# Second query half split between the Scalar and Vector engines, its low part moved to the Pool engine, and the value, validity and context-key steps re-placed in the attention loop

A Trainium2 kernel in raw Bass, reviewed for correctness before it was run.

## The reference

~~~python
import numpy as np
import jax
import jax.numpy as jnp
def _softmax(x, axis=-1):
    return jax.nn.softmax(x, axis=axis)
def _gelu(x):
    return jax.nn.gelu(x, approximate=True)
def _silu(x):
    return jax.nn.silu(x)
def _sigmoid(x):
    return jax.nn.sigmoid(x)
def _layernorm(x, axis=-1, eps=1e-05):
    m = jnp.mean(x, axis=axis, keepdims=True)
    v = jnp.var(x, axis=axis, keepdims=True)
    return (x - m) / jnp.sqrt(v + eps)
def _scatter_add(tgt, idx, src, axis=0):
    return tgt.at[idx].add(src)
def _segment_sum(src, seg, n):
    return jax.ops.segment_sum(src, seg, n)
kernel_name = 'mk_decoder_preln_d1_seqx_r8_ec0aa5'
def setup_inputs(seed: int=0):
    np.random.seed(seed)
    _w = jnp.asarray
    def _rec_inputs():
        import jax
        import jax.numpy as jnp
        _rk = jax.random.key(seed)
        x = -0.000125 + 0.9999 * jax.random.normal(jax.random.fold_in(_rk, 1), (2, 256, 256), jnp.float32)
        _lenS = 256 - jax.random.randint(jax.random.fold_in(_rk, 7), (2,), 0, max(1, 256 // 4) + 1, jnp.int32)
        _lenS2 = 512 - jax.random.randint(jax.random.fold_in(_rk, 8), (2,), 0, max(1, 512 // 4) + 1, jnp.int32)
        _ctx_2048P = jax.random.normal(jax.random.fold_in(_rk, 11), (2, 16, 256), jnp.float32)
        _ctx_2048c = jax.random.dirichlet(jax.random.fold_in(_rk, 511), 0.3 * jnp.ones((16,), jnp.float32), (2, 512))
        _ctx_2048t = jnp.einsum('bsk,bkd->bsd', _ctx_2048c, _ctx_2048P)
        _ctx_2048t = _ctx_2048t * jax.lax.rsqrt(jnp.mean(jnp.square(_ctx_2048t)) + 1e-12) * 0.953939
        ctx_2048 = -0.000514642 + 1.00011 * (_ctx_2048t + 0.3 * jax.random.normal(jax.random.fold_in(_rk, 611), (2, 512, 256), jnp.float32))
        _validS = jnp.arange(256)[None, :] < _lenS[:, None]
        _validS2 = jnp.arange(512)[None, :] < _lenS2[:, None]
        _causal = jnp.tril(jnp.ones((256, 256), dtype=bool))
        mask_BxS2_bk0 = jnp.logical_not(jnp.broadcast_to(_validS2[:, :], (2, 512)))
        return (x, ctx_2048, mask_BxS2_bk0)
    x, ctx_2048, mask_BxS2_bk0 = _rec_inputs()
    def _L0_attn_setup():
        import jax, jax.numpy as jnp
        import numpy as np
        N_HEADS = 16
        key = jax.random.key(seed)
        ks = jax.random.split(key, 9)
        B, S, D = (2, 256, 256)
        s = 0.02
        return {'X': jax.random.normal(ks[0], (B, S, D), jnp.float32), 'Wq': jax.random.normal(ks[1], (D, D), jnp.float32) * s, 'bq': jax.random.normal(ks[2], (D,), jnp.float32) * s, 'Wk': jax.random.normal(ks[3], (D, D), jnp.float32) * s, 'bk': jax.random.normal(ks[4], (D,), jnp.float32) * s, 'Wv': jax.random.normal(ks[5], (D, D), jnp.float32) * s, 'bv': jax.random.normal(ks[6], (D,), jnp.float32) * s, 'Wo': jax.random.normal(ks[7], (D, D), jnp.float32) * s, 'bo': jax.random.normal(ks[8], (D,), jnp.float32) * s}
    _L0_attn_all = _L0_attn_setup()
    _L0_attn_in = {k: v for k, v in _L0_attn_all.items() if k in ('Wq', 'bq', 'Wk', 'bk', 'Wv', 'bv', 'Wo', 'bo')}
    del _L0_attn_all
    def _L0_xattn_setup():
        import jax, jax.numpy as jnp
        import numpy as np
        key = jax.random.key(seed)
        k1, k2, k3 = jax.random.split(key, 3)
        B, S, D, M = (8, 256, 256, 128)
        hidden_states = jax.random.normal(k1, (B, S, D), dtype=jnp.float32)
        memory_tokens = jax.random.normal(k2, (B, M, D), dtype=jnp.float32)
        memory_mask = jax.random.randint(k3, (B, M), 0, 2).astype(jnp.bool_)
        return {'hidden_states': hidden_states, 'memory_tokens': memory_tokens, 'memory_mask': memory_mask}
    _L0_xattn_all = _L0_xattn_setup()
    _L0_xattn_in = {k: v for k, v in _L0_xattn_all.items() if k in ()}
    del _L0_xattn_all
    def _L0_ffn_setup():
        import jax, jax.numpy as jnp
        import numpy as np
        ALPHA = 1.702
        LIMIT = 7.0
        TOP_K = 4
        B, S, H = (1, 128, 256)
        E, D = (16, 256)
        key = jax.random.key(seed)
        ks = jax.random.split(key, 7)
        s = 0.02
        return {'hidden_states': jax.random.normal(ks[0], (B, S, H), dtype=jnp.float32), 'router_weight': jax.random.normal(ks[1], (E, H), dtype=jnp.float32) * s, 'router_bias': jax.random.normal(ks[2], (E,), dtype=jnp.float32) * s, 'gate_up_proj': jax.random.normal(ks[3], (E, H, 2 * D), dtype=jnp.float32) * s, 'gate_up_proj_bias': jax.random.normal(ks[4], (E, 2 * D), dtype=jnp.float32) * s, 'down_proj': jax.random.normal(ks[5], (E, D, H), dtype=jnp.float32) * s, 'down_proj_bias': jax.random.normal(ks[6], (E, H), dtype=jnp.float32) * s}
    _L0_ffn_all = _L0_ffn_setup()
    _L0_ffn_in = {k: v for k, v in _L0_ffn_all.items() if k in ('router_weight', 'router_bias', 'gate_up_proj', 'gate_up_proj_bias', 'down_proj', 'down_proj_bias')}
    del _L0_ffn_all
    return {'x': x, 'ctx_2048': ctx_2048, 'mask_BxS2_bk0': mask_BxS2_bk0, 'L0_attn_Wq': _L0_attn_in['Wq'], 'L0_attn_bq': _L0_attn_in['bq'], 'L0_attn_Wk': _L0_attn_in['Wk'], 'L0_attn_bk': _L0_attn_in['bk'], 'L0_attn_Wv': _L0_attn_in['Wv'], 'L0_attn_bv': _L0_attn_in['bv'], 'L0_attn_Wo': _L0_attn_in['Wo'], 'L0_attn_bo': _L0_attn_in['bo'], 'L0_ffn_router_weight': _L0_ffn_in['router_weight'], 'L0_ffn_router_bias': _L0_ffn_in['router_bias'], 'L0_ffn_gate_up_proj': _L0_ffn_in['gate_up_proj'], 'L0_ffn_gate_up_proj_bias': _L0_ffn_in['gate_up_proj_bias'], 'L0_ffn_down_proj': _L0_ffn_in['down_proj'], 'L0_ffn_down_proj_bias': _L0_ffn_in['down_proj_bias']}
def reference(x, ctx_2048, mask_BxS2_bk0, L0_attn_Wq, L0_attn_bq, L0_attn_Wk, L0_attn_bk, L0_attn_Wv, L0_attn_bv, L0_attn_Wo, L0_attn_bo, L0_ffn_router_weight, L0_ffn_router_bias, L0_ffn_gate_up_proj, L0_ffn_gate_up_proj_bias, L0_ffn_down_proj, L0_ffn_down_proj_bias):
    import jax
    import jax.numpy as jnp
    def _L0_attn_ref(X, Wq, bq, Wk, bk, Wv, bv, Wo, bo):
        import jax, jax.numpy as jnp
        import numpy as np
        N_HEADS = 16
        B, S, D = X.shape
        H = N_HEADS
        d_head = D // H
        scale = jnp.asarray(1.0 / np.sqrt(np.sqrt(d_head)), X.dtype)
        Q = (X @ Wq.T + bq).reshape(B, S, H, d_head) * scale
        K = (X @ Wk.T + bk).reshape(B, S, H, d_head) * scale
        V = (X @ Wv.T + bv).reshape(B, S, H, d_head)
        scores = jnp.einsum('bqhd,bkhd->bhqk', Q, K)
        causal = jnp.tril(jnp.ones((S, S), bool))
        scores = jnp.where(causal[None, None], scores, -jnp.inf)
        attn = jax.nn.softmax(scores.astype(jnp.float32), axis=-1).astype(X.dtype)
        out = jnp.einsum('bhqk,bkhd->bqhd', attn, V).reshape(B, S, D)
        return out @ Wo.T + bo
    def _L0_xattn_ref(hidden_states, memory_tokens, memory_mask):
        import jax, jax.numpy as jnp
        import numpy as np
        B, S, D = hidden_states.shape
        scale = 1.0 / jnp.sqrt(jnp.asarray(D, hidden_states.dtype))
        scores = jnp.einsum('bsd,bmd->bsm', hidden_states, memory_tokens) * scale
        neg_inf = jnp.asarray(-1e+30, scores.dtype)
        scores = jnp.where(memory_mask[:, None, :], scores, neg_inf)
        attn = jax.nn.softmax(scores, axis=-1)
        readout = jnp.einsum('bsm,bmd->bsd', attn, memory_tokens)
        valid_b = jnp.any(memory_mask, axis=-1)
        out = jnp.where(valid_b[:, None, None], readout, jnp.zeros_like(readout))
        return out
    def _L0_ffn_ref(hidden_states, router_weight, router_bias, gate_up_proj, gate_up_proj_bias, down_proj, down_proj_bias):
        import jax, jax.numpy as jnp
        import numpy as np
        ALPHA = 1.702
        LIMIT = 7.0
        TOP_K = 4
        B, S, H = (1, 128, 256)
        E, D = (16, 256)
        batch, seq, hdim = hidden_states.shape
        x = hidden_states.reshape(-1, hdim)
        T = x.shape[0]
        logits = x @ router_weight.T + router_bias
        top_val, top_idx = jax.lax.top_k(logits, TOP_K)
        top_val = jax.nn.softmax(top_val, axis=-1)
        router_scores = jnp.zeros_like(logits).at[jnp.arange(T)[:, None], top_idx].set(top_val)
        gate_up = jnp.einsum('th,ehd->etd', x, gate_up_proj) + gate_up_proj_bias[:, None, :]
        gate = gate_up[..., ::2]
        up = gate_up[..., 1::2]
        gate = jnp.minimum(gate, LIMIT)
        up = jnp.clip(up, -LIMIT, LIMIT)
        glu = gate * jax.nn.sigmoid(gate * ALPHA)
        out = jnp.einsum('etd,edh->eth', (up + 1.0) * glu, down_proj) + down_proj_bias[:, None, :]
        out = out * router_scores.T[:, :, None]
        out = out.sum(axis=0)
        return out.reshape(batch, seq, hdim)
    x = x + _L0_attn_ref(_layernorm(x, axis=-1), L0_attn_Wq, L0_attn_bq, L0_attn_Wk, L0_attn_bk, L0_attn_Wv, L0_attn_bv, L0_attn_Wo, L0_attn_bo)
    x = x + _L0_xattn_ref(_layernorm(x, axis=-1), ctx_2048, mask_BxS2_bk0)
    x = x + _L0_ffn_ref(_layernorm(x, axis=-1), L0_ffn_router_weight, L0_ffn_router_bias, L0_ffn_gate_up_proj, L0_ffn_gate_up_proj_bias, L0_ffn_down_proj, L0_ffn_down_proj_bias)
    return x
_drawn_inputs = setup_inputs
def setup_inputs(seed=0):
    import zlib
    import numpy as np
    out = dict(_drawn_inputs(seed))
    spreads = {}
    factors = {'L0_attn_Wq': 8.0,
     'L0_attn_bq': 8.0,
     'L0_attn_Wk': 8.0,
     'L0_attn_bk': 64.0,
     'L0_attn_Wv': 3.89,
     'L0_attn_bv': 8.0,
     'L0_attn_Wo': 3.657,
     'L0_attn_bo': 3.177,
     'L0_ffn_router_bias': 8.0,
     'L0_ffn_gate_up_proj_bias': 43.906,
     'L0_ffn_down_proj_bias': 6.436,
     'L0_ffn_gate_up_proj': 3.075,
     'L0_ffn_down_proj': 2.695}
    for name, (base, spread) in spreads.items():
        noise = np.random.default_rng([zlib.crc32(name.encode()), seed]).standard_normal(out[name].shape)
        drawn = base * np.exp(spread * noise) if base else spread * noise
        out[name] = jnp.asarray(drawn.astype(out[name].dtype))
    for name, factor in factors.items():
        out[name] = (out[name] * factor).astype(out[name].dtype)
    return out
~~~

## The kernel before

This version passed the check below.

Parts that the change does not touch are left out, as marked.

~~~python
import math
from contextlib import ExitStack
import concourse.bass as bass
from concourse import mybir
F32 = mybir.dt.float32
F32R = mybir.dt.float32r
BF16 = mybir.dt.bfloat16
U8 = mybir.dt.uint8
ALU = mybir.AluOpType
ACT = mybir.ActivationFunctionType
AX = mybir.AxisListType
P = 128
B, S, D = 2, 256, 256
M = 512
H, DH = 16, 16
E, F = 16, 256
TOP_K = 4
T = B * S
NC = T // P
QC = S // P
KD = D // P
KM = M // P
HG = 4
NG = H // HG
G8 = P // DH
BLK = 3
HP = 32
EPS = 1e-5
ALPHA, LIMIT = 1.702, 7.0
GLU_MAX = LIMIT / (1.0 + math.exp(-ALPHA * LIMIT))
NEG = -1e30
HUGE = 3e38
GU = 2 * F * KD
DW = D * KD
ROWS3 = 2 * 32 + E
def decoder_layer(nc, x_d, ctx_d, ctxT_d, wqkv_d, wo_d, params_d, rows_d, mask_d, dbias_d, we_d, out_d):
    ctx = ExitStack()
    with ctx:
        def sb(name, shape, dt=F32):
            return ctx.enter_context(nc.sbuf_tensor(name, shape, dt))
        def sem(name):
            return ctx.enter_context(nc.semaphore(name))
        PS = ctx.enter_context(nc.psum_tensor("PS", [P, 8, 512], F32))
        first_use = ExitStack()
        x = first_use.enter_context(nc.sbuf_tensor("x", [P, NC, D], F32))
        ctxT = first_use.enter_context(nc.sbuf_tensor("ctxT", [P, B * KD, M], F32))
        wqkv = first_use.enter_context(nc.sbuf_tensor("wqkv", [P, 3, KD, D], F32))
# ... lines 48 to 59 left out
        dbias3 = sb("dbias3", [ROWS3, D], F32R)
        low_rows = sb("low_rows", [ROWS3, 1])
        raw_g = [sb(f"raw_g{i}", [P, GU]) for i in range(2)]
        raw_w = [sb(f"raw_w{i}", [P, DW]) for i in range(2)]
        bq, bk = params[:, 0:2], params[:, 2:4]
        gub = params[:, 4:4 + 4 * E].rearrange("p (e g m) -> p e g m", e=E, g=2)
        routerT = params[:, 4 + 4 * E:].rearrange("p (k e) -> p k e", k=KD)
        bv_b, bo_b, rb_b = rows[:, 0:D], rows[:, D:2 * D], rows[:, 2 * D:]
        ident = sb("ident", [P, P])
        causal = sb("causal", [P, BLK * P])
        headmask = sb("headmask", [P, G8])
        parity = sb("parity", [P, 2])
        warm = sb("warm", [P, 512], BF16)
        half = sb("half", [P, NC])
        eps = sb("eps", [P, 1])
        lnv = sb("lnv", [P, NC])
        ones_f = sb("ones_f", [P, E])
        xb = sb("xb", [P, NC, D])
        xn = sb("xn", [P, NC, D])
        wqkv_high, wqkv_low = (sb(n, [P, 3, KD, D], F32R) for n in ("wqkv_high", "wqkv_low"))
        kT = sb("kT", [P, KD, T])
        qpar = sb("qpar", [P, KD, 2, T])
        vp = sb("vp", [P, NC, H, HP])
        pr = sb("pr", [P, 2, 2, BLK * P])
        pt = sb("pt", [P, 2, HG, BLK, P])
# ... lines 85 to 125 left out
        XH = sb("XH", [P, KD, T], F32R)
        XL = sb("XL", [P, KD, T], F32R)
# ... lines 128 to 131 left out
        HH = [sb(f"HH{i}", [P, KD, T], F32R) for i in range(2)]
        HL = [sb(f"HL{i}", [P, KD, T], F32R) for i in range(2)]
        bup1 = sb("bup1", [P, E, 2])
        kh, kl = ([X[0][:, m, :] for m in range(KD)] for X in (HH, HL))
        qh, ql = ([X[1][:, m, :].rearrange("p (r b q) -> p r b q", r=2, b=B) for m in range(KD)] for X in (HH, HL))
        q2 = [qpar[:, m, :, :].rearrange("p r (b c q) -> p r b c q", b=B, c=QC)[:, :, :, QC - 1, :] for m in range(KD)]
        keys_flat = qpar[:, :, :, :].rearrange("p k r t -> p (k r t)")
        pt_flat = pt[:, :, :, :, :].rearrange("p s h c q -> p (s h c q)")
        xp = [keys_flat[:, i * M:(i + 1) * M] for i in range(2)]
# ... lines 141 to 143 left out
        acc = x3
        qkv_in = [sem(f"w{n}_in") for n in "qkv"]
        x_in = [sem(f"x_in{c}") for c in range(NC)]
        param_in, row_in, ctx_in, ctxT_in, wo_in, mask_in, dbias_in = (
            sem(n) for n in ("param_in", "row_in", "ctx_in", "ctxT_in", "wo_in", "mask_in", "dbias_in"))
        raw_g_in = [sem(f"raw_g_in{i}") for i in range(2)]
        raw_w_in = [sem(f"raw_w_in{i}") for i in range(2)]
        const_step, xb_done, ident_done, warm_done = (sem(n) for n in ("const_step", "xb_done", "ident_done", "warm_done"))
        dve_step = sem("dve_step")
        bn_done, stat_done, rstd_done, xn_done = sem("bn_done"), sem("stat_done"), sem("rstd_done"), sem("xn_done")
        lnT_done = sem("lnT_done")
        eps_done, ln_done = sem("eps_done"), sem("ln_done")
        tH_done, tL_done = sem("tH_done"), sem("tL_done")
        wqkv_high_done, wqkv_low_done = ([sem(f"w{n}_{part}_done") for n in "qkv"] for part in ("high", "low"))
        attT_done = [sem(f"attT_done{b}") for b in range(B)]
        q_ps, k_ps, v_ps = sem("q_ps"), sem("k_ps"), sem("v_ps")
        q_done, k_done, v_done = sem("q_done"), sem("k_done"), sem("v_done")
        parity_done, mask_done, causal_done = sem("parity_done"), sem("mask_done"), sem("causal_done")
        sc_done, max_done, exp_done, pT_done = sem("sc_done"), sem("max_done"), sem("exp_done"), sem("pT_done")
        pt_done = [sem(f"pt_done{j}") for j in range(2)]
        av_done, o_done = sem("av_done"), sem("o_done")
        back_done, att_done, proj_done = (sem(n) for n in ("back_done", "att_done", "proj_done"))
        pen_done, valid_done = sem("pen_done"), sem("valid_done")
        router_high, router_low = sem("router_high"), sem("router_low")
        cth_done, ctl_done = sem("cth_done"), sem("ctl_done")
# ... lines 169 to 171 left out
        xh_done, xl_done = sem("xh_done"), sem("xl_done")
        kh_done, kl_done, qh_done, ql_done = (sem(n) for n in ("kh_done", "kl_done", "qh_done", "ql_done"))
        logit_ps, dlog_done, elog_done, score_done = sem("logit_ps"), sem("dlog_done"), sem("elog_done"), sem("score_done")
        scoreT_ps, scoreT_done, dbias_ps = sem("scoreT_ps"), sem("scoreT_done"), sem("dbias_ps")
# ... lines 176 to 181 left out
        XS_BANK, XT_BANK, XV_BANK = (7, 2, 4, 5), (3, 4, 6, 3), (1, 2, 4, 5)
        NV = 2 * B * NG
        Q_BANK = (2, 7)
        TAIL = 2 * NG + 3
# ... lines 186 to 189 left out
        LAST = E - 1
        LAST_BANK = (6, 6, 7, 0)
        PARTS = [(b, m) for b in range(B) for m in range(KD)]
# ... lines 193 to 203 left out
        def _(sp):
            for c in (0, 2):
                sp.dma_start(x[:, c, :], xv[:, c, :]).then_inc(x_in[c], 16)
            for j in (1, 0, 2):
                sp.dma_start(wqkv[:, j], wqkv_d[:, j]).then_inc(qkv_in[j], 16)
            sp.dma_start(rows[:, :], rows_d.rearrange("(a n) -> a n", a=1).to_broadcast([P, 2 * D + E])).then_inc(row_in, 16)
            for e in range(2):
                sp.dma_start(raw_g[e][:, :], we_d[e, :, 0:GU]).then_inc(raw_g_in[e], 16)
# ... lines 212 to 231 left out
        def _(pool):
            step = [0]
            def link(ins):
                step[0] += 1
                ins.then_inc(const_step, 1)
                pool.wait_ge(const_step, step[0])
            g = nc.gpsimd
            g.memset(warm[:, :], 0.0).then_inc(warm_done, 1)
# ... lines 240 to 251 left out
                g.affine_select(out=causal[:, cols], in_=causal[:, cols], compare_op=ALU.is_ge, fill=-NEG, base=0,
                                pattern=[[-1, P]], channel_multiplier=1).then_inc(causal_done, 1)
            g.memset(ones_f[:, :], 1.0)
            g.memset(vp[:, :, :, DH:HP], 1.0)
            g.memset(dbias[:, :], 0.0).then_inc(dbias_zero, 1)
            link(g.memset(low_rows[:, :], -1.0))
            link(g.memset(low_rows[0:64, :], 0.0))
            g.memset(score3[:, :, :], 0.0).then_inc(score3_zero, 1)
            def rstds(n):
                chunks = slice((n - 1) % B * QC, (n - 1) % B * QC + QC)
                pool.wait_ge(stat_done, n + 2)
                g.tensor_tensor(rstd[:, chunks], ve[:, chunks], half[:, chunks], ALU.pow).then_inc(rstd_done, 1)
            def add_output_bias():
                pool.wait_ge(row_in, 16)
                for c in range(NC):
                    pool.wait_ge(x_in[c], 16)
                    i = g.tensor_tensor(xb[:, c, :], x[:, c, :], bo_b, ALU.add)
                i.then_inc(xb_done, 1)
            def low_projection(j):
                pool.wait_ge(wqkv_high_done[j], 1)
                g.tensor_tensor(wqkv_low[:, j, :, :], wqkv[:, j, :, :], wqkv_high[:, j, :, :].bitcast(F32), ALU.subtract
                                ).then_inc(wqkv_low_done[j], 1)
            low_projection(1)
            pool.wait_ge(qkv_in[0], 16)
            g.tensor_copy(wqkv_high[:, 0, :, :], wqkv[:, 0, :, :]).then_inc(wqkv_high_done[0], 1)
            low_projection(0)
            low_projection(2)
            def low_gate_up(e, slot):
                wait(pool, whg_done, e + 1)
                wait(pool, gu_done, (e - 1) * 4)
                g.tensor_tensor(WLg[slot][:, :, :, :].rearrange("p k g f -> p (k g f)"), raw_g[slot][:, :],
                                WHg[slot][:, :, :, :].rearrange("p k g f -> p (k g f)").bitcast(F32), ALU.subtract
                                ).then_inc(wlg_done, 1)
            def low_down(e, slot):
                wait(pool, whd_done, e + 1)
                wait(pool, y_done, (e - 1) * 2)
                g.tensor_tensor(WLd[slot][:, :, :].rearrange("p k d -> p (k d)"), raw_w[slot][:, :],
                                WHd[slot][:, :, :].rearrange("p k d -> p (k d)").bitcast(F32), ALU.subtract
                                ).then_inc(wld_done, 1)
            def low_keys(m):
                pool.wait_ge(kh_done, m + 1)
                g.tensor_tensor(kl[m], kT[:, m, :], kh[m].bitcast(F32), ALU.subtract).then_inc(kl_done, 1)
            def masks():
                def linked(ins):
                    step[0] += 1
                    ins.then_inc(const_step, 1)
                    pool.wait_ge(const_step, step[0])
                pool.wait_ge(mask_in, 16)
                linked(g.tensor_copy(pen[:, :], mask8[:, :]))
                pool.wait_ge(valid_done, B)
                for b in range(B):
                    g.tensor_scalar(pen[:, b * M:(b + 1) * M], pen[:, b * M:(b + 1) * M], valid[:, b:b + 1], -NEG,
                                    ALU.subtract, ALU.mult).then_inc(pen_done, 1)
            def split_router():
                pool.wait_ge(param_in, 16)
                g.tensor_copy(rth, routerT).then_inc(router_high, 1)
                pool.wait_ge(router_high, 1)
                g.tensor_tensor(rtl, routerT, rth.bitcast(F32), ALU.subtract).then_inc(router_low, 1)
            def split_keys(b):
                pool.wait_ge(ctxT_in, 16)
                if b == 1:
                    pool.wait_ge(v_ps, NC)
                raw = ctxT[:, b * KD:(b + 1) * KD, :]
                g.tensor_copy(cth[b], raw).then_inc(cth_done, 1)
                pool.wait_ge(cth_done, b + 1)
                g.tensor_tensor(ctl[b], raw, cth[b].bitcast(F32), ALU.subtract).then_inc(ctl_done, 1)
            def high_gate_up(e):
                pool.wait_ge(raw_g_in[e], 16)
                g.tensor_copy(WHg[e][:, :, :, :].rearrange("p k g f -> p (k g f)"), raw_g[e][:, :]).then_inc(whg_done, 1)
            def high_down(e):
                pool.wait_ge(raw_w_in[e], 16)
                g.tensor_copy(WHd[e][:, :, :].rearrange("p k d -> p (k d)"), raw_w[e][:, :]).then_inc(whd_done, 1)
            low_keys(0)
            add_output_bias()
            low_keys(1)
            high_gate_up(0)
            low_gate_up(0, 0)
            high_down(0)
            low_down(0, 0)
            high_gate_up(1)
            low_gate_up(1, 1)
            split_router()
            split_keys(0)
            masks()
            split_keys(1)
            rstds(1)
            pool.wait_ge(dbias_in, 48)
            g.tensor_copy(dbias_high[:, :], dbias[:, :]).then_inc(dbias_split, 1)
            pool.wait_ge(dbias_split, 1)
            g.tensor_scalar(dbias_high[:, :], dbias_high[:, :].bitcast(F32), low_rows[:, 0:1], None, ALU.mult).then_inc(dbias_split, 1)
            pool.wait_ge(dbias_split, 2)
            g.tensor_tensor(dbias3[:, :], dbias[:, :], dbias_high[:, :].bitcast(F32), ALU.add).then_inc(dbias_split, 1)
            rstds(2)
            rstds(3)
            rstds(4)
            def expert(e, slot, pair):
                if not isinstance(e, int) or e + 2 < E:
# ... lines 349 to 351 left out
            def last():
                pass
            all_experts(pool, expert, last)
        @block.scalar
        def _(act):
# ... lines 357 to 362 left out
            def deviations(b):
                cs = slice(b * QC, (b + 1) * QC)
                act.wait_ge(stat_done, b + 1)
                a.activation(lnv[:, cs], mv[:, cs, 1], ACT.Ln, bias=eps[:, 0:1]).then_inc(ln_done, 1)
                act.wait_ge(ln_done, b + 1)
                a.activation(rstd[:, cs], lnv[:, cs], ACT.Exp, scale=-0.5).then_inc(rstd_done, 1)
            def high_turned(b):
                act.wait_ge(lnT_done, b + 1)
# ... lines 371 to 384 left out
                a.activation(WHg[slot][:, :, :, :].rearrange("p k g f -> p (k g f)"), raw_g[slot][:, :], ACT.Copy
                             ).then_inc(whg_done, 1)
            def high_down(e, slot, pair):
                act.wait_ge(raw_w_in[slot], pair * 16 + 16)
                wait(act, y_done, (e - 1) * 2)
                a.activation(WHd[slot][:, :, :].rearrange("p k d -> p (k d)"), raw_w[slot][:, :], ACT.Copy
                             ).then_inc(whd_done, 1)
            def high_keys(m):
                act.wait_ge(k_done, m + 1)
                a.activation(kh[m], kT[:, m, :], ACT.Copy).then_inc(kh_done, 1)
            def high_queries(m):
                for r in range(2):
                    act.wait_ge(q_done, 2 * m + r + 1)
                    i = a.activation(qh[m][:, r], q2[m][:, r], ACT.Copy)
                i.then_inc(qh_done, 1)
            high_keys(0)
            high_queries(0)
            high_keys(1)
            def exps(v):
                for j in range(2):
                    act.wait_ge(max_done, 2 * v + j + 1)
                    if v >= 2:
                        act.wait_ge(pT_done, 2 * v + j - 3)
                    for qc, cols in ((0, slice(0, P)), (1, slice(P, BLK * P))):
                        i = a.activation(pr[:, v % 2, j, cols], masked[:, v % 2, j, cols], ACT.Exp,
                                         bias=nmax[:, v % 2, j, qc:qc + 1], scale=-1.0)
                    i.then_inc(exp_done, 1)
            def context_exp(c):
                act.wait_ge(xbias_done, c + 1)
                a.activation(xp[c % 2], xp[c % 2], ACT.Exp, bias=xbias[:, c:c + 1], scale=xscale[:, c:c + 1],
                             accum_out=xsum[:, c:c + 1]).then_inc(xexp_done, 1)
            def context_take(c):
                act.wait_ge(xpT_done, c + 1)
                if c >= 2:
                    act.wait_ge(xav_done, c - 1)
                a.activation(xpt[c % 2].rearrange("p h q -> p (h q)"), PS[:, XT_BANK[c], :], ACT.Copy
                             ).then_inc(xpt_done, 1)
            def turned(bank, tokens):
                n = tokens.stop - tokens.start
                return PS[:, bank, 0:KD * n].rearrange("p (k n) -> p k n", k=KD)
            def high_tokens(bank, n, tokens, done):
                act.wait_ge(lnT_done, n)
                a.activation(XH[:, :, tokens], turned(bank, tokens), ACT.Copy).then_inc(done, 1)
            for v in range(NV + 2):
                if v == 2:
                    high_queries(1)
                if v == NV - 1:
                    high_tokens(7, 4, slice(0, S), yh_done)
                if v < NV:
                    exps(v)
                if v == NV - 2:
                    w = v - 1
                    act.wait_ge(pT_done, 2 * w + 1)
                    act.wait_ge(av_done, w // 2 - 1)
                    act.wait_ge(pt_done[0], w)
                    a.activation(pt[:, w // 2 % 2, 2 * (w % 2), :, :].rearrange("p c q -> p (c q)"),
                                 PS[:, 2 * (w % 3), 0:BLK * P], ACT.Copy).then_inc(pt_done[0], 1)
                if 1 <= v <= NV:
# ... lines 443 to 446 left out
                    a.activation(pt[:, w // 2 % 2, 2 * (w % 2) + 1, :, :].rearrange("p c q -> p (c q)"),
                                 PS[:, 2 * (w % 3) + 1, 0:BLK * P], ACT.Copy).then_inc(pt_done[1], 1)
                if v >= 3 and v % 2 == 1:
                    u = (v - 3) // 2
                    b, hg = divmod(u, NG)
# ... lines 452 to 479 left out
            act.wait_ge(dlog_done, 1)
            a.activation(elog[:, :, :], dlog[:, :, :], ACT.Tanh, scale=0.125).then_inc(elog_done, 1)
            def expert(e, slot, pair):
                def take(m):
                    act.wait_ge(gu_done, e * 4 + (2 * m + 1))
                    wait(act, hid_done, e * 2 + (m - 1))
                    a.activation(glu[:, m, :], PS[:, 2 * m, :], ACT.Gelu_apprx_sigmoid, bias=gub[:, bass.ds(e, 1), 0, m]
                                 ).then_inc(glu_done, 1)
                    act.wait_ge(gu_done, e * 4 + (2 * m + 2))
                    a.activation(upc[:, m, :], PS[:, 2 * m + 1, :], ACT.Identity, bias=bup1[:, bass.ds(e, 1), m]
                                 ).then_inc(up_done, 1)
                def high(m):
# ... lines 492 to 497 left out
                high(1)
                if isinstance(e, int) and e == 0:
                    act.wait_ge(scoreT_ps, 1)
                    a.activation(scoreT[:, :], PS[0:ROWS3, 6, :], ACT.Copy).then_inc(scoreT_done, 1)
# ... lines 502 to 505 left out
            def last():
                def take(b, m):
                    half_ = slice(b * S, (b + 1) * S)
                    act.wait_ge(gu_done, LAST * 4 + 2 * m + 1)
                    act.wait_ge(hid_done, LAST * KD)
                    a.activation(glu[:, m, half_], PS[:, 2 * m, half_], ACT.Gelu_apprx_sigmoid, bias=gub[:, LAST, 0, m:m + 1]
                                 ).then_inc(glu_done, 1)
                    act.wait_ge(gu_done, LAST * 4 + 2 * m + 2)
                    a.activation(upc[:, m, half_], PS[:, 2 * m + 1, half_], ACT.Identity, bias=bup1[:, LAST, m:m + 1]
                                 ).then_inc(up_done, 1)
                for b in range(B):
# ... lines 517 to 520 left out
        def _(dve):
# ... lines 522 to 536 left out
            def normalise(src, n, chunks):
                dve.wait_ge(rstd_done, n + 1)
                for c in chunks:
                    v_.tensor_scalar(xn[:, c, :], src[:, c, :], mv[:, c, 0:1], rstd[:, c:c + 1], ALU.subtract, ALU.mult
                                     ).then_inc(xn_done, 1)
            for b in range(B):
# ... lines 543 to 551 left out
            def low_turned(b):
                dve.wait_ge(tH_done, b + 1)
                v_.tensor_tensor(XL[:, :, b * S:(b + 1) * S], PS[:, b, :].rearrange("p (k n) -> p k n", k=KD),
                                 XH[:, :, b * S:(b + 1) * S].bitcast(F32), ALU.subtract).then_inc(tL_done, 1)
            low_turned(0)
            low_turned(1)
            def take_keys(m):
                dve.wait_ge(k_ps, m + 1)
                v_.tensor_scalar(kT[:, m, :], PS[:, 4 + m, :], bk[:, m:m + 1], DH ** -0.25, ALU.add, ALU.mult
                                 ).then_inc(k_done, 1)
            def take_queries(m):
                dve.wait_ge(q_ps, m + 1)
                for r in range(2):
                    v_.tensor_scalar(qpar[:, m, r, :], PS[:, Q_BANK[m], :], bq[:, m:m + 1], parity[:, r:r + 1], ALU.add, ALU.mult
                                     ).then_inc(q_done, 1)
            def low_queries(m):
                dve.wait_ge(qh_done, m + 1)
                v_.tensor_tensor(ql[m], q2[m], qh[m].bitcast(F32), ALU.subtract).then_inc(ql_done, 1)
            dve.wait_ge(mask_done, 1)
            v_.tensor_reduce(parity[:, :], headmask[:, :].rearrange("p (i r) -> p r i", r=2), AX.X, ALU.add).then_inc(parity_done, 1)
            dve.wait_ge(parity_done, 1)
            dve.wait_ge(param_in, 16)
            take_keys(0)
            take_queries(0)
            take_keys(1)
            low_queries(0)
            def take_values(b):
                for c in range(b * QC, (b + 1) * QC):
                    dve.wait_ge(v_ps, c // 2 * 2 + 2)
                    v_.tensor_tensor(vp[:, c, :, 0:DH], PS[:, 6 + c // 2, (c % 2) * D:(c % 2 + 1) * D].rearrange("p (h d) -> p h d", d=DH),
                                     bv_b.rearrange("p (h d) -> p h d", d=DH), ALU.add).then_inc(v_done, 1)
            def outputs(b, qc, bank):
                dve.wait_ge(back_done, b * QC + qc + 1)
                heads = PS[:, bank, :].rearrange("p (h i) -> p h i", i=HP)
                link(v_.reciprocal(rsum[:, qc, :], heads[:, :, DH]))
                v_.tensor_tensor(att[:, b * QC + qc, :].rearrange("p (h i) -> p h i", i=DH), heads[:, :, 0:DH],
                                 rsum[:, qc, :].unsqueeze(2).to_broadcast([P, H, DH]), ALU.mult).then_inc(att_done, 1)
            def residual(b, j, place):
                dve.wait_ge(proj_done, b * QC + j + 1)
                link(v_.tensor_tensor(x2[:, b * QC + j, :], place, xb[:, b * QC + j, :], ALU.add))
                row_stats(x2, b * QC + j)
            def centre(b):
                cs = slice(b * QC, (b + 1) * QC)
                dve.wait_ge(bn_done, NC + (b + 1) * QC)
# ... lines 596 to 599 left out
                for c in range(b * QC, (b + 1) * QC):
                    v_.tensor_scalar(xn[:, c, :], x2[:, c, :], mv[:, c, 0:1], None, ALU.subtract).then_inc(xn_done, 1)
            def context_scale(b):
                cs = slice(b * QC, (b + 1) * QC)
                dve.wait_ge(rstd_done, b + 3)
                link(v_.tensor_scalar(xscale[:, cs], rstd[:, cs], D ** -0.5, None, ALU.mult))
            def context_max(c):
                dve.wait_ge(xs_done, c + 1)
                if c >= 2:
                    dve.wait_ge(xpT_done, c - 1)
                link(v_.tensor_tensor_reduce(out=xp[c % 2], in0=PS[:, XS_BANK[c], :], in1=pen[:, c // QC * M:(c // QC + 1) * M],
                                             scale=1.0, scalar=-HUGE, op0=ALU.add, op1=ALU.max, accum_out=xmax[:, c:c + 1]))
                v_.tensor_scalar(xbias[:, c:c + 1], xmax[:, c:c + 1], -1.0, xscale[:, c:c + 1], ALU.mult, ALU.mult
                                 ).then_inc(xbias_done, 1)
            def context_weight(c):
                dve.wait_ge(xexp_done, c + 1)
                link(v_.reciprocal(xrec[:, c:c + 1], xsum[:, c:c + 1]))
                link(v_.tensor_tensor(xrv[:, c:c + 1], xrec[:, c:c + 1], valid[:, c // QC:c // QC + 1], ALU.mult))
            def context_out(c):
                dve.wait_ge(xav_done, c + 1)
                v_.scalar_tensor_tensor(out=x3[:, c, :], in0=PS[:, XV_BANK[c], 0:D], scalar=xrv[:, c:c + 1],
                                        in1=x2[:, c, :], op0=ALU.mult, op1=ALU.add).then_inc(x3_done, 1)
            def context_stats(c):
                dve.wait_ge(x3_done, c + 1)
                row_stats(x3, c)
            def low_tokens(bank, high, n, tokens, done):
                dve.wait_ge(high, n)
                count = tokens.stop - tokens.start
                v_.tensor_tensor(XL[:, :, tokens], PS[:, bank, 0:KD * count].rearrange("p (k n) -> p k n", k=KD),
                                 XH[:, :, tokens].bitcast(F32), ALU.subtract).then_inc(done, 1)
            for v in range(NV + 2):
                if v == 0:
                    dve.wait_ge(causal_done, 2)
                if v < NV:
                    for j in range(2):
                        dve.wait_ge(sc_done, 2 * v + j + 1)
                        if v >= 2:
                            dve.wait_ge(exp_done, 2 * v + j - 3)
                        for qc, cols in ((0, slice(0, P)), (1, slice(P, BLK * P))):
                            i = v_.tensor_tensor_reduce(out=masked[:, v % 2, j, cols], in0=PS[:, 2 * (v % 3) + j, cols],
                                                        in1=causal[:, cols], scale=1.0, scalar=HUGE, op0=ALU.add, op1=ALU.min,
                                                        accum_out=nmax[:, v % 2, j, qc:qc + 1])
                        i.then_inc(max_done, 1)
                if v == 0:
                    dve.wait_ge(row_in, 16)
                    take_values(0)
                if v == NV - 1:
                    low_tokens(7, yh_done, 1, slice(0, S), yl_done)
                if v == NV:
                    context_scale(0)
                    dve.wait_ge(pen_done, B)
                    context_max(0)
                if v == TAIL:
                    outputs(0, 1, 7)
                if v == 1:
                    take_queries(1)
                if v == 2:
                    low_queries(1)
                if v == 3:
                    take_values(1)
                if 1 <= v <= NV and v != NV - 2:
                    w = v - 1
                    dve.wait_ge(pT_done, 2 * w + 1)
                    if w >= 4:
                        dve.wait_ge(av_done, w // 2 - 1)
                    v_.tensor_copy(pt[:, w // 2 % 2, 2 * (w % 2), :, :].rearrange("p c q -> p (c q)"),
                                   PS[:, 2 * (w % 3), 0:BLK * P]).then_inc(pt_done[0], 1)
                if v in (5, 6):
                    b = v - 5
                    dve.wait_ge(mask_in, 16)
                    v_.tensor_reduce(valid[:, b:b + 1], mask8[:, b * M:(b + 1) * M], AX.X, ALU.max).then_inc(valid_done, 1)
                if v == TAIL - 1:
                    outputs(0, 0, 7)
                if v == TAIL + 1:
                    dve.wait_ge(xb_done, 1)
                    dve.wait_ge(proj_done, QC)
                    residual(0, 0, PS[:, 7, 0:D])
                if v == TAIL + 2:
                    residual(0, 1, PS[:, 7, D:2 * D])
                if v == TAIL + 3:
                    centre(0)
# ... lines 681 to 718 left out
            kth = top8[:, :, TOP_K - 1:TOP_K].to_broadcast([P, NC, E])
            v_.tensor_tensor(dlog[:, :, :], logits[:, :, :], top8[:, :, 0:1].to_broadcast([P, NC, E]), ALU.subtract
                             ).then_inc(dlog_done, 1)
            v_.tensor_tensor(gt[:, :, :], logits[:, :, :], kth, ALU.is_gt)
            link(v_.tensor_tensor(eq[:, :, :], logits[:, :, :], kth, ALU.is_equal))
            link(v_.tensor_reduce(cnt[:, :], gt[:, :, :], AX.X, ALU.add))
            v_.tensor_scalar(need[:, :], cnt[:, :], -1.0, float(TOP_K), ALU.mult, ALU.add)
            for c in range(NC):
                i = v_.tensor_tensor_scan(rank[:, c, :], ones_f[:, :], eq[:, c, :], 0.0, ALU.mult, ALU.add)
            link(i)
            dve.wait_ge(elog_done, 1)
            v_.tensor_scalar(root[:, :, :], elog[:, :, :], -1.0, 1.0, ALU.mult, ALU.add)
            link(v_.tensor_tensor(within[:, :, :], rank[:, :, :], need[:, :].unsqueeze(2).to_broadcast([P, NC, E]), ALU.is_le))
            v_.reciprocal(esel[:, :, :], root[:, :, :])
            link(v_.tensor_tensor(sel_eq[:, :, :], eq[:, :, :], within[:, :, :], ALU.mult))
            v_.scalar_tensor_tensor(out=root[:, :, :], in0=elog[:, :, :], scalar=1.0, in1=esel[:, :, :], op0=ALU.add, op1=ALU.mult)
            link(v_.tensor_tensor(sel[:, :, :], sel_eq[:, :, :], gt[:, :, :], ALU.add))
            link(v_.tensor_tensor(esel[:, :, :], root[:, :, :], root[:, :, :], ALU.mult))
            link(v_.tensor_tensor(elog[:, :, :], esel[:, :, :], esel[:, :, :], ALU.mult))
            link(v_.tensor_tensor(esel[:, :, :], elog[:, :, :], sel[:, :, :], ALU.mult))
            link(v_.tensor_reduce(etot[:, :], esel[:, :, :], AX.X, ALU.add))
# ... lines 740 to 754 left out
            def expert(e, slot, pair):
                def product(m):
# ... lines 757 to 761 left out
                    v_.scalar_tensor_tensor(out=hid[:, m, :], in0=glu[:, m, :], scalar=GLU_MAX, in1=upc[:, m, :],
                                            op0=ALU.min, op1=ALU.mult).then_inc(hid_done, 1)
                def low(m):
                    dve.wait_ge(hh_done, e * 2 + (m + 1))
# ... lines 766 to 779 left out
            def last():
                first = LAST * KD + 1
                def product(b, m):
# ... lines 783 to 789 left out
                    v_.scalar_tensor_tensor(out=hid[:, m, half_], in0=glu[:, m, half_], scalar=GLU_MAX, in1=upc[:, m, half_],
                                            op0=ALU.min, op1=ALU.mult).then_inc(hid_done, 1)
                for b in range(B):
                    for m in range(KD):
# ... lines 794 to 803 left out
        def _(pe):
# ... lines 805 to 864 left out
            def scores(v):
# ... lines 866 to 868 left out
                if v in (0, 4):
                    pe.wait_ge(kl_done, g + 1)
                    pe.wait_ge(ql_done, g + 1)
                if v == 2:
                    pe.wait_ge(k_done, KD)
# ... lines 874 to 913 left out
            def project(b, places):
                for j in range(QC):
                    c = b * QC + j
                    pe.wait_ge(attT_done[b], 1 if b == 0 else j + 1)
                    for k in range(KD):
                        i = t.matmul(places[j], attT[:, k, c * P:(c + 1) * P], wo[:, k, :],
                                     start=(k == 0), stop=(k == KD - 1))
                    i.then_inc(proj_done, 1)
            def context_scores(c):
                b = c // QC
                pe.wait_ge(yl_done, 1 if b == 0 else c)
                pe.wait_ge(ctl_done, b + 1)
                n = 0
# ... lines 927 to 948 left out
                    for k in range(KD):
                        t.matmul(PS[:, 7, c * 2 * E:(c + 1) * 2 * E], XH[:, k, c * P:(c + 1) * P], router_parts[:, k, :],
                                 start=(k == 0), stop=False)
                        i = t.matmul(PS[:, 7, c * 2 * E:c * 2 * E + E], XL[:, k, c * P:(c + 1) * P], rth[:, k, :],
                                     start=False, stop=(k == KD - 1))
                i.then_inc(logit_ps, 1)
            for v in range(NV + 2):
                if v < NV:
                    scores(v)
                if v == 1:
                    project_heads(0, 1, Q_BANK[1], q_ps)
                if v == 3:
                    pe.wait_ge(q_done, 2 * KD)
                    project_values(1)
                if v == TAIL:
                    pe.wait_ge(att_done, 1)
                    turn_back(0, 1, 7)
                if v == TAIL + 1:
                    pe.wait_ge(wo_in, 16)
                    project(0, [PS[:, 7, j * D:(j + 1) * D] for j in range(QC)])
                if v == NV - 1:
                    transposes(xn, 0, 7, xn_done, NC + QC)
                if v == NV:
                    context_scores(0)
                if 1 <= v <= NV:
                    turn(v - 1)
                if v == NV + 1:
                    context_scores(1)
                if v >= 3 and v % 2 == 1:
                    values((v - 3) // 2)
                if v == TAIL - 1:
# ... lines 980 to 1009 left out
            def first_gate_up(b, m):
                if m == 0:
                    pe.wait_ge(wlg_done, 1)
                    pe.wait_ge(xl_done, 1 if b == 0 else 3)
                for part in range(2):
                    n = 0
# ... lines 1016 to 1036 left out
            def gate_up(e, slot):
                pe.wait_ge(wlg_done, e + 1)
                for m in range(2):
                    for part in range(2):
                        wait(pe, glu_done if part == 0 else up_done, e * 2 + (m - 1))
                        n = 0
                        for k in range(KD):
# ... lines 1044 to 1088 left out
def kernel(**inputs):
# ... lines 1090 to 1113 left out
    args = [nc.dram_tensor(n, v.shape, mybir.dt.from_np(v.dtype), kind="ExternalInput").ap() for n, v in arrays.items()]
    out = nc.dram_tensor("out_d", (B, S, D), F32, kind="ExternalOutput").ap()
# ... lines 1116 to 1119 left out
~~~

## The change

The change takes work off the Vector engine in the first trips of the attention loop. The odd-parity copy of the second query block is evacuated by the Scalar engine as `Identity(parity * ps + odd_bias)`, with `odd_bias = bq * parity` precomputed, and its low part is formed on the Pool engine. The first value block is taken before the loop, the second value block and the mask reductions move to later trips, and both context key splits run before the mask work on Pool.

~~~diff
--- before.py
+++ after.py
@@ -68,8 +68,9 @@
         ident = sb("ident", [P, P])
         causal = sb("causal", [P, BLK * P])
         headmask = sb("headmask", [P, G8])
         parity = sb("parity", [P, 2])
+        odd_bias = sb("odd_bias", [P, 1])
         warm = sb("warm", [P, 512], BF16)
         half = sb("half", [P, NC])
         eps = sb("eps", [P, 1])
         lnv = sb("lnv", [P, NC])
@@ -152,8 +153,9 @@
         dve_step = sem("dve_step")
         bn_done, stat_done, rstd_done, xn_done = sem("bn_done"), sem("stat_done"), sem("rstd_done"), sem("xn_done")
         lnT_done = sem("lnT_done")
         eps_done, ln_done = sem("eps_done"), sem("ln_done")
+        odd_bias_done, odd_queries = sem("odd_bias_done"), sem("odd_queries")
         tH_done, tL_done = sem("tH_done"), sem("tL_done")
         wqkv_high_done, wqkv_low_done = ([sem(f"w{n}_{part}_done") for n in "qkv"] for part in ("high", "low"))
         attT_done = [sem(f"attT_done{b}") for b in range(B)]
         q_ps, k_ps, v_ps = sem("q_ps"), sem("k_ps"), sem("v_ps")
@@ -260,8 +262,11 @@
             def rstds(n):
                 chunks = slice((n - 1) % B * QC, (n - 1) % B * QC + QC)
                 pool.wait_ge(stat_done, n + 2)
                 g.tensor_tensor(rstd[:, chunks], ve[:, chunks], half[:, chunks], ALU.pow).then_inc(rstd_done, 1)
+            def low_queries():
+                pool.wait_ge(qh_done, 2)
+                g.tensor_tensor(ql[1], q2[1], qh[1].bitcast(F32), ALU.subtract).then_inc(ql_done, 1)
             def add_output_bias():
                 pool.wait_ge(row_in, 16)
                 for c in range(NC):
                     pool.wait_ge(x_in[c], 16)
@@ -326,15 +331,16 @@
             low_keys(1)
             high_gate_up(0)
             low_gate_up(0, 0)
             high_down(0)
+            low_queries()
             low_down(0, 0)
             high_gate_up(1)
             low_gate_up(1, 1)
             split_router()
             split_keys(0)
+            split_keys(1)
             masks()
-            split_keys(1)
             rstds(1)
             pool.wait_ge(dbias_in, 48)
             g.tensor_copy(dbias_high[:, :], dbias[:, :]).then_inc(dbias_split, 1)
             pool.wait_ge(dbias_split, 1)
@@ -393,11 +399,19 @@
                 act.wait_ge(k_done, m + 1)
                 a.activation(kh[m], kT[:, m, :], ACT.Copy).then_inc(kh_done, 1)
             def high_queries(m):
                 for r in range(2):
-                    act.wait_ge(q_done, 2 * m + r + 1)
+                    if m == 1 and r == 1:
+                        act.wait_ge(odd_queries, 1)
+                    else:
+                        act.wait_ge(q_done, 2 * m + r + 1)
                     i = a.activation(qh[m][:, r], q2[m][:, r], ACT.Copy)
                 i.then_inc(qh_done, 1)
+            def take_odd_queries():
+                act.wait_ge(odd_bias_done, 1)
+                act.wait_ge(q_ps, 2)
+                a.activation(qpar[:, 1, 1, :], PS[:, Q_BANK[1], :], ACT.Identity, bias=odd_bias[:, 0:1], scale=parity[:, 1:2]
+                             ).then_inc(odd_queries, 1)
             high_keys(0)
             high_queries(0)
             high_keys(1)
             def exps(v):
@@ -426,8 +440,9 @@
                 act.wait_ge(lnT_done, n)
                 a.activation(XH[:, :, tokens], turned(bank, tokens), ACT.Copy).then_inc(done, 1)
             for v in range(NV + 2):
                 if v == 2:
+                    take_odd_queries()
                     high_queries(1)
                 if v == NV - 1:
                     high_tokens(7, 4, slice(0, S), yh_done)
                 if v < NV:
@@ -560,9 +575,9 @@
                 v_.tensor_scalar(kT[:, m, :], PS[:, 4 + m, :], bk[:, m:m + 1], DH ** -0.25, ALU.add, ALU.mult
                                  ).then_inc(k_done, 1)
             def take_queries(m):
                 dve.wait_ge(q_ps, m + 1)
-                for r in range(2):
+                for r in range(2 - m):
                     v_.tensor_scalar(qpar[:, m, r, :], PS[:, Q_BANK[m], :], bq[:, m:m + 1], parity[:, r:r + 1], ALU.add, ALU.mult
                                      ).then_inc(q_done, 1)
             def low_queries(m):
                 dve.wait_ge(qh_done, m + 1)
@@ -570,8 +585,9 @@
             dve.wait_ge(mask_done, 1)
             v_.tensor_reduce(parity[:, :], headmask[:, :].rearrange("p (i r) -> p r i", r=2), AX.X, ALU.add).then_inc(parity_done, 1)
             dve.wait_ge(parity_done, 1)
             dve.wait_ge(param_in, 16)
+            v_.tensor_tensor(odd_bias[:, :], bq[:, 1:2], parity[:, 1:2], ALU.mult).then_inc(odd_bias_done, 1)
             take_keys(0)
             take_queries(0)
             take_keys(1)
             low_queries(0)
@@ -579,8 +595,10 @@
                 for c in range(b * QC, (b + 1) * QC):
                     dve.wait_ge(v_ps, c // 2 * 2 + 2)
                     v_.tensor_tensor(vp[:, c, :, 0:DH], PS[:, 6 + c // 2, (c % 2) * D:(c % 2 + 1) * D].rearrange("p (h d) -> p h d", d=DH),
                                      bv_b.rearrange("p (h d) -> p h d", d=DH), ALU.add).then_inc(v_done, 1)
+            dve.wait_ge(row_in, 16)
+            take_values(0)
             def outputs(b, qc, bank):
                 dve.wait_ge(back_done, b * QC + qc + 1)
                 heads = PS[:, bank, :].rearrange("p (h i) -> p h i", i=HP)
                 link(v_.reciprocal(rsum[:, qc, :], heads[:, :, DH]))
@@ -639,34 +657,29 @@
                             i = v_.tensor_tensor_reduce(out=masked[:, v % 2, j, cols], in0=PS[:, 2 * (v % 3) + j, cols],
                                                         in1=causal[:, cols], scale=1.0, scalar=HUGE, op0=ALU.add, op1=ALU.min,
                                                         accum_out=nmax[:, v % 2, j, qc:qc + 1])
                         i.then_inc(max_done, 1)
-                if v == 0:
-                    dve.wait_ge(row_in, 16)
-                    take_values(0)
                 if v == NV - 1:
                     low_tokens(7, yh_done, 1, slice(0, S), yl_done)
                 if v == NV:
                     context_scale(0)
                     dve.wait_ge(pen_done, B)
                     context_max(0)
                 if v == TAIL:
                     outputs(0, 1, 7)
-                if v == 1:
-                    take_queries(1)
-                if v == 2:
-                    low_queries(1)
-                if v == 3:
-                    take_values(1)
                 if 1 <= v <= NV and v != NV - 2:
                     w = v - 1
                     dve.wait_ge(pT_done, 2 * w + 1)
                     if w >= 4:
                         dve.wait_ge(av_done, w // 2 - 1)
                     v_.tensor_copy(pt[:, w // 2 % 2, 2 * (w % 2), :, :].rearrange("p c q -> p (c q)"),
                                    PS[:, 2 * (w % 3), 0:BLK * P]).then_inc(pt_done[0], 1)
-                if v in (5, 6):
-                    b = v - 5
+                if v == 1:
+                    take_queries(1)
+                if v == 5:
+                    take_values(1)
+                if v in (7, 8):
+                    b = v - 7
                     dve.wait_ge(mask_in, 16)
                     v_.tensor_reduce(valid[:, b:b + 1], mask8[:, b * M:(b + 1) * M], AX.X, ALU.max).then_inc(valid_done, 1)
                 if v == TAIL - 1:
                     outputs(0, 0, 7)
@@ -957,9 +970,10 @@
                     scores(v)
                 if v == 1:
                     project_heads(0, 1, Q_BANK[1], q_ps)
                 if v == 3:
-                    pe.wait_ge(q_done, 2 * KD)
+                    pe.wait_ge(q_done, 2 * KD - 1)
+                    pe.wait_ge(odd_queries, 1)
                     project_values(1)
                 if v == TAIL:
                     pe.wait_ge(att_done, 1)
                     turn_back(0, 1, 7)
~~~

## The check

The check is the build for the chip, then a run in the instruction-level simulator with its race detector on. The run must end, and the outputs must be finite and agree with the reference within bounds. The ways it can end:

A. it passes
B. a data race: two accesses to the same memory (SBUF, PSUM or DRAM) that nothing orders, a PSUM bank conflict among them
C. a semaphore race: a wait that different increments can meet, or an increment or clear that is not ordered with a wait and can change what the wait sees
D. deadlock or hang: instructions wait on each other for ever, whether the build finds the cycle, the simulator stops, or the run times out
E. NaN or inf turns up in an output or on the way
F. wrong values: finite, but they differ from the reference by more than the check allows
G. a read of memory that was never written or still holds another tile's data, or an access out of bounds
H. the build refuses the kernel: no space, an operand or instruction that the hardware rules do not allow, or a check of the builder such as low-precision accumulation
I. the chip stops the program with an error

## The review, before the run

**Query counts.** `for r in range(2 - m)` gives `q_done` two increments for m=0 and one for m=1, so 3 in all.
- `high_queries(0)` waits for 1 and 2. `high_queries(1)` waits for `q_done` 3, then `odd_queries` 1.
- PE at v=3 waits for `2 * KD - 1` = 3 and for `odd_queries`. No shown wait still asks for 4.

**qpar[:, 1, 1, :].** ACT writes it, and its own read is behind `act.wait_ge(odd_queries, 1)`. Pool reads it after `qh_done` 2, which follows that wait. PE reads m=1 from v=4, after its v=3 waits and `ql_done` 2. The later `xp` reuse covers only the m=0 half. Safe.

**odd_bias and parity.** DVE waits for `parity_done` and `param_in` before the product. ACT waits for `odd_bias_done`, which also covers `parity`. The result `ps*parity + bq*parity` equals the old `(ps + bq)*parity` apart from rounding. `context_exp` already passes pointer bias and scale together.

**ql_done.** DVE now increments it first and Pool second.
- Pool's increment follows `qh_done` 2, which follows ACT's wait on `q_ps` 2. PE raises that after `scores(0)`, which itself waited for `ql_done` 1.
- So the first wait can be met only by DVE, and the two increments are ordered.

**Deadlock.**
- ACT at v=2 needs `q_ps` 2 (PE at v=1) and `q_done` 3 (DVE at v=1). DVE there needs `pT_done` 1, hence only `exps(0)`. PE at v=3 needs ACT's work ahead of `exps(2)`. No cycle.
- Pool blocks in `low_queries` until ACT v=2. Its earlier work, `kl_done` 2 included, is already done.
- The early `take_values(0)` waits for `row_in` and `v_ps` 2, after DVE has supplied `ql_done` 1.
- `valid` at v=7 and 8 feeds `masks`, and `pen_done` is needed only at v=16. `rstds(1)` needs `stat_done` 3, which comes from `centre(0)` at v=14.

**Value block 1.** `project_values(1)` fills bank 7 at v=3, and DVE now reads it at v=5. The next PE use of bank 7 is `turn_back` around v=10. By then the score-bank recycling should have waited for a `pt_done[0]` raised after `take_values(1)` in DVE order. Batch 1's values start at u=4, v=11. The `v_done` wait inside `values` is not shown: a wait for all four chunks at v=3 would now hang, while the per-batch count fits.

**split_keys(1) before masks.** It keeps `pool.wait_ge(v_ps, NC)`, which looks like the guard for storage shared with the projection operands. Losing the incidental order after `valid_done` matters only if the hidden alias has another reader.

**Pool operands.** The new subtract has the form of `low_keys`, fp32 minus bitcast fp32 into F32R. `q2[1]` has r step 512 and b step 256, so it is regular. The extra tile is 4 bytes per partition.

**Least trusted place: bank 7 during the split evacuation.** DVE's `take_queries(1)` and ACT's `take_odd_queries` both read all of `PS[:, 7, :]` after `q_ps` 2.
- ACT's wait for `q_done` 3 comes only afterwards, in `high_queries(1)`, so nothing orders the two reads.
- They touch no written bytes, and PE waits for both before it refills the bank. It is not a value hazard in the usual read/write sense.
- The Trainium skill's page "PSUM — Partial Sum Buffer" says two engines on one bank and quadrant collide on silicon, reads against reads included.
- In time they probably miss each other. After the second max of v=1, DVE has about 0.5 µs of `pt` copy and 0.65 µs of query read. ACT has about 0.9 µs of exps and 0.5 µs of `pt` copy first. If the PE transposes come late, they could overlap.
- The outcome turns on whether the race detector counts two unordered PSUM reads as a bank conflict. A conventional rule needs one write. Waiting for `q_done` 3 before the ACT read would remove the doubt.

Chances: A 0.54, B 0.32, C 0.03, D 0.05, E 0.01, F 0.02, G 0.01, H 0.02, I 0.00.

Forecast: A

## The result

The version failed with a data race.

~~~text
PsumBankConflict: PSUM bank conflict (core 0): Activation READ(PS) and the earlier DVE READ(PS) both use PSUM bank 7, partitions 0-31, and nothing orders them: the earlier instruction is DVE instruction #41 and engine Activation is only synchronized with DVE instructions through #39. Two engines may not access one 2048-byte PSUM bank within the same 32-partition quadrant at the same time, reads included and whether or not their bytes overlap (here partitions 0-127 on DVE and 0-127 on Activation): the bank is one single-ported RAM per partition and the hardware does not arbitrate. On trn2 the NEFF runs to completion and NRT reports TRAINIUM_NC_ERROR_TYPE_PSUM_COLLISION (NRT_EXEC_COMPLETED_WITH_ERR, code 1004), a colliding read can return corrupted data and a colliding Activation or DVE write is mostly dropped; measured for every pairing of a PE write, an Activation read or write and a DVE read or write in one block, clean across quadrants and across banks. Order the two with a semaphore wait, or put them on different banks. (neuron-cc's scheduler fences such pairs, in a pass concourse does not run; Tile serializes the accesses to each PSUM bank.)
Prior Instruction I-811 : DVE TensorScalarPtr wait:S[q_ps]>=2 out=[dt.float32@qpar_set+1024:[[2048, 128], [1, 512]]] in=[dt.float32@PS_set+3584:[[4096, 128], [1, 512]], dt.float32@params_set+1:[[100, 128], [1, 1]], dt.float32@parity_set:[[2, 128], [1, 1]]] op0=AluOpType.add reverse0=False op1=AluOpType.mult reverse1=False apply_transpose=False is_tensor_scalar_addr=False is_scalar_tensor_tensor=False is_tensor_tensor_scan=False negate_second_output=False  update:S[q_done]++1
Current Instruction I-310 : ACT Activation wait:S[q_ps]>=2 out=[dt.float32@qpar_set+1536:[[2048, 128], [1, 512]]] in=[dt.float32@PS_set+3584:[[4096, 128], [1, 512]], dt.float32@odd_bias_set:[[1, 128], [1, 1]], dt.float32@parity_set+1:[[2, 128], [1, 1]], 0] func=ActivationFunctionType.Identity  update:S[odd_queries]++1
~~~

## The repair

A later version passed the same check. Against the failing version:

~~~diff
--- before.py
+++ after.py
@@ -402,19 +402,19 @@
                 for r in range(2):
                     if m == 1 and r == 1:
                         act.wait_ge(odd_queries, 1)
                     else:
                         act.wait_ge(q_done, 2 * m + r + 1)
                     i = a.activation(qh[m][:, r], q2[m][:, r], ACT.Copy)
                 i.then_inc(qh_done, 1)
             def take_odd_queries():
                 act.wait_ge(odd_bias_done, 1)
-                act.wait_ge(q_ps, 2)
+                act.wait_ge(q_done, 3)
                 a.activation(qpar[:, 1, 1, :], PS[:, Q_BANK[1], :], ACT.Identity, bias=odd_bias[:, 0:1], scale=parity[:, 1:2]
                              ).then_inc(odd_queries, 1)
             high_keys(0)
             high_queries(0)
             high_keys(1)
             def exps(v):
                 for j in range(2):
                     act.wait_ge(max_done, 2 * v + j + 1)
                     if v >= 2:
~~~

## Why

**The fault.** Two engines read one PSUM bank, and no semaphore orders the two reads. `Q_BANK = (2, 7)`, so both instructions read `PS[:, 7, :]`, all 128 partitions and 512 columns.

- DVE at v=1: `take_queries(1)` waits for `q_ps` 2 and reads `PS[:, Q_BANK[m], :]` into `qpar[:, 1, 0, :]`. This is I-811, with `update:S[q_done]++1`.
- ACT at v=2: `take_odd_queries()` waits for `odd_bias_done` 1 and `act.wait_ge(q_ps, 2)`, then reads `PS[:, Q_BANK[1], :]` into `qpar[:, 1, 1, :]`. This is I-310.

Before the change DVE made both reads, one after the other on one queue. The change gave one of them to ACT and guarded it only against the producer. `q_ps` 2 says that PE has filled the bank. It releases both readers at once.

**What ACT knows of DVE.** The tool puts DVE's read at instruction #41 and says Activation is synchronized through #39. That fits the code.

1. At v=1 ACT runs `exps(1)`, whose second wait is `max_done` 2·1+1+1 = 4. DVE raises it on the last `tensor_tensor_reduce` of v=1, which fits #39.
2. DVE's next instruction is the `tensor_copy` into `pt` with w=0, which fits #40. It raises `pt_done[0]`.
3. The next is `take_queries(1)`, which fits #41.
4. ACT enters v=2 and calls `take_odd_queries()` before `exps(2)`. The `odd_bias_done` it waits for comes from before DVE's attention loop, so it adds nothing later than #39.

The first ACT wait that covers #41 is `q_done` 2·1+0+1 = 3, in `high_queries(1)`. It stands after the PSUM read. The numbering is matched on the assumption that it counts engine instructions and leaves waits out.

**The repair.** One line changes: `act.wait_ge(q_ps, 2)` becomes `act.wait_ge(q_done, 3)`.

- `q_done` gets two increments from `take_queries(0)` and, with `range(2 - m)`, one from `take_queries(1)`. The value 3 therefore means that DVE's read of bank 7 has completed.
- The dropped wait is not missed. DVE's own `dve.wait_ge(q_ps, m + 1)` comes before that third increment, so PE's write is still ordered before ACT's read.
- No cycle appears in the code shown. At v=1 DVE needs `sc_done` 4, `pT_done` 1 and `q_ps` 2 before the read, and in the code shown none of them depends on ACT's v=2 work.
- PE's refill at v=3 already waited for both readers.

This cures the fault: the two reads can no longer overlap. The later version passed the check with only this line different. `odd_bias`, the Pool `low_queries`, the move of `take_values` and the mask reductions, and the order of `split_keys(1)` have no part in it, since the repair leaves them as they are.

**Not settled.** The message is about missing order. It does not show whether the two reads overlapped in simulated time.

## On a chip

It can do harm on a chip: the Trainium skill's page "PSUM — Partial Sum Buffer" reports that a ScalarE read against a VectorE read of one bank and quadrant raised `PSUM_COLLISION` on every execute of a test that made the two streams overlap, with colliding reads mostly returning wrong data. Here wrong data could go into `qpar` if the two reads fall together. No chip run of this kernel is shown, so whether they do is not settled.

## The review in hindsight

The review found the pair. It named both reads of `PS[:, 7, :]`, saw that ACT's wait for `q_done` 3 comes too late, wrote "nothing orders the two reads", and proposed the wait that the repair uses. It still forecast A, with B at 0.32.

Two steps leaned that way. The first is "A conventional rule needs one write." Two points above it the review had already cited the PSUM page that counts reads against reads. On a single-ported bank the shared resource is the bank, so the usual read/write rule did not apply. "It is not a value hazard in the usual read/write sense" holds as worded, but the same cited page says that colliding readers mostly get wrong data.

The second is "In time they probably miss each other", backed by estimated durations. A race detector asks for an ordering edge, and the chain could be counted without running. ACT's last knowledge of DVE is `max_done` 4, and the `pt` copy and the read of bank 7 come after it. Since "nothing orders the two reads" had been established, the forecast should have been B.

## What to carry to other kernels

When one of two evacuations of a PSUM bank moves to another engine, the queue order that kept them apart is lost, and a shared wait on the producer releases both readers together. Count read against read between the Scalar and Vector engines as a conflict for each bank and 32-partition quadrant. Find the last semaphore wait ahead of the second read by which its engine knows the other, and check that it covers the other's read and not only the producer's write. Estimated timing does not stand in for that edge.
